# A change to a kernel

A Trainium2 kernel in raw Bass. Each change is traced through the code before it is run; then its result is given, and at the end why.

## The inputs

The reference program's inputs, by name, type and shape:

~~~text
L0_attn_x: float32 [1, 1024, 256]
L0_attn_w_qkv: float32 [256, 768]
L0_attn_w_out: float32 [256, 256]
L0_attn_decay_param: float32 [16]
L0_ffn_router_w: float32 [8, 256]
L0_ffn_w_gate_up: float32 [8, 256, 1024]
L0_ffn_w_down: float32 [8, 512, 256]
L0_ffn_shared_gate_up: float32 [256, 1024]
L0_ffn_shared_down: float32 [512, 256]
~~~

## The kernel

This version passes the check below. Parts that the changes do not touch are left out, as marked.

~~~python
from contextlib import ExitStack
import concourse.bass as bass
from concourse import mybir
ALU = mybir.AluOpType
ACT = mybir.ActivationFunctionType
AX = mybir.AxisListType
F32 = mybir.dt.float32
F32R = mybir.dt.float32r
BF16 = mybir.dt.bfloat16
I32 = mybir.dt.int32
P = 128
HEADS = 16
EPS_LN = 1e-5
EPS_DEN = 1e-6
SLOTS = 144
HS = SLOTS // 2
WARM = 14
def build(nc, x, w_qkv, w_out, decay_param, router_w, w_gate_up, w_down, shared_gate_up, shared_down, out):
    _, T, D = x.shape
    E, _, F2 = w_gate_up.shape
    F = F2 // 2
    NT = T // P
    KC = D // P
    FC = F // P
    NH = T // 512
    TH = NT // NH
    HC = HEADS // KC
    HD = D // HEADS
    TILES = (T + E * (SLOTS - 1)) // SLOTS
    STEPS = (T - 1) // SLOTS
    ROWS = (TILES + 3) * SLOTS
    x_rows = x.rearrange("a (i p) d -> p (a i) d", p=P)
    out_rows = out.rearrange("a (i p) d -> p (a i) d", p=P)
    sorted_rows = nc.dram_tensor("sorted_rows", (ROWS, D), F32, kind="Internal").ap()
    rden_rows = nc.dram_tensor("rden_rows", (NT * D, P), F32, kind="Internal").ap()
    den_rows = nc.dram_tensor("den_rows", (NT * HEADS, P), F32, kind="Internal").ap()
    with ExitStack() as ctx:
        def sb(name, shape, dt):
            return ctx.enter_context(nc.sbuf_tensor(name, shape, dt))
        def sem(name):
            return ctx.enter_context(nc.semaphore(name))
        ident = sb("ident", [P, P], F32)
        before = sb("before", [P, P], BF16)
        ones = sb("ones", [P, P], BF16)
        nothing = sb("nothing", [P, P], BF16)
        eps = sb("eps", [P, 1], F32)
        root_eps = sb("root_eps", [P, 1], F32)
        head_of = sb("head_of", [P, KC, HEADS], F32)
        head_r = sb("head_r", [P, KC, HEADS], F32R)
        spread = sb("spread", [HEADS, KC, P], F32)
        em = sb("em", [P, E], F32)
        em_int = sb("em_int", [P, E], I32)
        steps_int = sb("steps_int", [P, E, STEPS + 1], I32)
        steps = sb("steps", [P, E, STEPS + 1], F32)
        restart = sb("restart", [P, E, NT], F32)
        ones8 = sb("ones8", [P, E], F32)
        ZK = 16
        ZW = ROWS * D // P // ZK
        zeros = sb("zeros", [P, ZW], F32)
        x_sb = sb("x_sb", [P, NT, D], F32)
        xn = sb("xn", [P, NT, D], F32)
        bn = sb("bn", [P, NT, 6], F32)
        mv = sb("mv", [P, NT, 2], F32)
        ve = sb("ve", [P, NT], F32)
        sd = sb("sd", [P, NT], F32)
        rs = sb("rs", [P, NT], F32)
        rt = sb("rt", [P, NT], F32)
        rstd = sb("rstd", [P, NT], F32)
# ... lines 69 to 94 left out
        wout = sb("wout", [P, KC, D], F32)
        dec_h = sb("dec_h", [HEADS, 1], F32)
        dec_in = sb("dec_in", [HEADS, 1], F32)
        dec_e = sb("dec_e", [HEADS, 1], F32)
        dec_1 = sb("dec_1", [HEADS, 1], F32)
        decay = sb("decay", [P, KC], F32)
        ez = sb("ez", [P, 2, 512], F32)
        rz = sb("rz", [P, 2, 512], F32)
# ... lines 103 to 112 left out
        sdn = sb("sdn", [P, FC, D], F32)
        hT_hi = [sb(f"hT_hi{n}", [P, FC, 512], F32R) for n in range(NH)]
        hT_lo = [sb(f"hT_lo{n}", [P, FC, 512], F32R) for n in range(NH)]
        gu = [sb(f"gu{p}", [P, KC, F2], F32) for p in range(2)]
        dn = [sb(f"dn{p}", [P, FC, D], F32) for p in range(2)]
# ... lines 118 to 122 left out
        hr = early[:, 2 * D:2 * D + FC * SLOTS].rearrange("p (f s) -> p f s", f=FC)
        lrow = early[0:2 * E, 0:T].rearrange("p (n t) -> p n t", n=NH)
        second_hi = wqkv_hi[:, :, :].rearrange("p c n -> p (c n)")
        second_lo = wqkv_lo[:, :, :].rearrange("p c n -> p (c n)")
        sdn_hi = second_hi[:, 0:FC * D].rearrange("p (f d) -> p f d", f=FC)
        sdn_lo = second_lo[:, 0:FC * D].rearrange("p (f d) -> p f d", f=FC)
        wout_hi = second_hi[:, FC * D:(FC + KC) * D].rearrange("p (c d) -> p c d", c=KC)
        wout_lo = second_lo[:, FC * D:(FC + KC) * D].rearrange("p (c d) -> p c d", c=KC)
        h_sb = sgu[:, 0, :].rearrange("p (b t) -> p b t", b=2)
        den_h = sgu[0:HEADS, 1, :]
        qk_hi, qk_lo = att_hi, att_lo
        act_sb = rz
        silu_early = early[:, 2 * D:].rearrange("p (b t) -> p b t", b=2)
        def silu_of(k):
            return (act_sb if k == LAST else silu_early)[:, k % 2, :]
        rspread = ksum
        y_tok = q_sb[:, :, :].rearrange("p c (j d) -> p (c j) d", d=D)
        ps = ctx.enter_context(nc.psum_tensor("ps", [P, 8, 512], F32))
        ROUTE = 6
        logit_ps = ps[:, 7, 0:NT * 2 * E].rearrange("p (i h e) -> p e i h", h=2, e=E)
        rank_ps = ps[:, ROUTE, 128:128 + NT * E]
        count_ps = ps[:, ROUTE, 192:192 + NT * E]
        s_x = [sem(f"s_x{n}") for n in range(2 * NH)]
        s_router = sem("s_router")
        s_dec = sem("s_dec")
        s_decp = sem("s_decp")
        s_wk = sem("s_wk")
        s_wv = sem("s_wv")
        s_wq = sem("s_wq")
        s_wout = sem("s_wout")
        s_sgu = sem("s_sgu")
        s_sdn = sem("s_sdn")
        s_gu = [sem(f"s_gu{p}") for p in range(2)]
        s_dn = [sem(f"s_dn{p}") for p in range(2)]
        s_zero = sem("s_zero")
        s_const = sem("s_const")
        s_var = sem("s_var")
        s_sd = sem("s_sd")
        s_rstd = sem("s_rstd")
        s_xn = sem("s_xn")
        s_xna = sem("s_xna")
        s_xT = sem("s_xT")
        s_rT = sem("s_rT")
        s_rhi = sem("s_rhi")
# ... lines 167 to 185 left out
        s_wlq = sem("s_wlq")
        s_dece = sem("s_dece")
        s_dech = sem("s_dech")
        s_decay = sem("s_decay")
        s_relu = sem("s_relu")
        s_qkv = sem("s_qkv")
# ... lines 192 to 234 left out
        s_acc = sem("s_acc")
        s_sum = sem("s_sum")
        s_fin = sem("s_fin")
        s_out = sem("s_out")
        s_dve = sem("s_dve")
        block = ctx.enter_context(nc.Block())
        gu_dram = w_gate_up.rearrange("e (c p) n -> e p c n", p=P)
        dn_dram = w_down.rearrange("e (c p) n -> e p c n", p=P)
        LAST = NH * FC - 1
        gate_bank = [4, 0, 2, 4, 0, 2, 4, 2]
        den_bank = [6, 3]
        bank_user = {3: 0, 4: 1, 5: 2, 6: 3}
        def three(o, w_hi, w_lo, m_hi, m_lo, start, stop):
            nc.tensor.matmul(o, w_hi, m_hi, start=start, stop=False)
            nc.tensor.matmul(o, w_hi, m_lo, start=False, stop=False)
            return nc.tensor.matmul(o, w_lo, m_hi, start=False, stop=stop)
        @block.sync
        def _(sp):
            def x_load(n):
                two = slice(2 * n, 2 * n + 2)
                sp.dma_start(x_sb[:, two, :], x_rows[:, two, :]).then_inc(s_x[n], 16)
            def w_load(j, s_w):
                cols = slice(j * D, (j + 1) * D)
                sp.dma_start(wqkv[:, :, cols], w_qkv.rearrange("(c p) n -> p c n", p=P)[:, :, cols]).then_inc(s_w, 16)
            x_load(0)
            x_load(1)
            w_load(1, s_wk)
            sp.wait_ge(s_x[1], 16)
            w_load(2, s_wv)
            x_load(2)
            x_load(3)
            w_load(0, s_wq)
            sp.wait_ge(s_wq, 16)
            sp.dma_start(sgu[:, :, :], shared_gate_up.rearrange("(c p) n -> p c n", p=P)).then_inc(s_sgu, 16)
            sp.wait_ge(s_const, 1)
            sp.dma_start(sorted_rows.rearrange("r d -> (r d)").rearrange("(p k w) -> p k w", p=P, k=ZK),
                         zeros[:, :].unsqueeze(1).broadcast_to([P, ZK, ZW])).then_inc(s_zero, 16)
            sp.dma_start(sdn[:, :, :], shared_down.rearrange("(c p) n -> p c n", p=P)).then_inc(s_sdn, 16)
            sp.dma_start(wout[:, :, :], w_out.rearrange("(c p) n -> p c n", p=P)).then_inc(s_wout, 16)
            for e in range(2):
                sp.dma_start(gu[e][:, :, :], gu_dram[e]).then_inc(s_gu[e], 16)
                sp.dma_start(dn[e][:, :, :], dn_dram[e]).then_inc(s_dn[e], 16)
            ends = []
            def sorted_load(t):
                sp.dma_start(xg, sorted_rows[bass.ds(t * SLOTS + SLOTS, SLOTS), :].rearrange("(j p) d -> p j d", p=HS)).then_inc(s_xg, 16)
            def rows_of(e):
                ends.append(sp.value_load(plan[0:1, e:e + 1], min_val=e + 1, max_val=TILES))
                with sp.Fori(ends[e - 1] if e else 0, ends[e]) as t:
                    sp.wait_ge(s_xgT, t + 2)
                    sorted_load(t + 2)
            def refill(e):
                p = e % 2
                rows_of(e)
                done = ends[e]
                sp.wait_ge(s_gup, 2 * done)
                sp.dma_start(gu[p][:, :, :], gu_dram[e + 2]).then_inc(s_gu[p], 16)
                sp.wait_ge(s_down, done)
                sp.dma_start(dn[p][:, :, :], dn_dram[e + 2]).then_inc(s_dn[p], 16)
            sp.wait_ge(s_scatter, 16 * NT)
            sp.wait_ge(s_wlk, 1)
            sp.wait_ge(s_wlv, 1)
            sp.wait_ge(s_wlq, 1)
            sp.dma_start(xg, sorted_rows[SLOTS:2 * SLOTS, :].rearrange("(j p) d -> p j d", p=HS)).then_inc(s_xg0, 16)
            sp.wait_ge(s_plan, 1)
            sp.wait_ge(s_xgT, 1)
            sp.dma_start(xg, sorted_rows[2 * SLOTS:3 * SLOTS, :].rearrange("(j p) d -> p j d", p=HS)).then_inc(s_xg, 16)
            for e in range(E - 2):
                refill(e)
            for e in range(E - 2, E):
                rows_of(e)
            sp.wait_ge(s_xg, 16 * ends[7] + 16)
            for i in range(NT):
                sp.wait_ge(s_fin, i + 1)
                sp.dma_start(out_rows[:, i, :], x_sb[:, i, :]).then_inc(s_out, 16)
            sp.wait_ge(s_out, 16 * NT)
        @block.gpsimd
        def _(pool):
            pool.memset(eps[:, :], EPS_LN)
            pool.memset(zeros[:, :], 0.0).then_inc(s_const, 1)
            pool.memset(ident[:, :], 0.0).then_inc(s_const, 1)
            pool.memset(ones[:, :], 1.0).then_inc(s_const, 1)
            pool.memset(nothing[:, :], 0.0)
            pool.memset(head_of[:, :, :], 1.0).then_inc(s_const, 1)
            pool.memset(spread[:, :, :], 1.0).then_inc(s_const, 1)
            pool.wait_ge(s_const, 5)
            pool.affine_select(out=ident[:, :], in_=ident[:, :], compare_op=ALU.not_equal, fill=1.0,
# ... lines 321 to 323 left out
            pool.affine_select(out=head_of[:, :, :], in_=head_of[:, :, :], compare_op=ALU.is_ge, fill=0.0,
                               base=0, pattern=[[P, KC], [-HD, HEADS]], channel_multiplier=1).then_inc(s_const, 1)
            pool.affine_select(out=spread[:, :, :], in_=spread[:, :, :], compare_op=ALU.is_ge, fill=0.0,
                               base=0, pattern=[[P, KC], [1, P]], channel_multiplier=-HD).then_inc(s_const, 1)
            pool.wait_ge(s_const, 9)
            pool.affine_select(out=head_of[:, :, :], in_=head_of[:, :, :], compare_op=ALU.is_ge, fill=0.0,
                               base=HD - 1, pattern=[[-P, KC], [HD, HEADS]], channel_multiplier=-1).then_inc(s_const, 1)
            pool.affine_select(out=spread[:, :, :], in_=spread[:, :, :], compare_op=ALU.is_ge, fill=0.0,
                               base=HD - 1, pattern=[[-P, KC], [-1, P]], channel_multiplier=HD).then_inc(s_const, 1)
            pool.iota(em_int[:, :], pattern=[[1, E]], base=-E, channel_multiplier=0).then_inc(s_const, 1)
# ... lines 334 to 351 left out
            for i in range(NT):
                pool.wait_ge(s_xs, i + 1)
                pool.indirect_dma_start(sorted_rows, bass.IndirectOffsetOnAxis(ap=slot_row[:, i:i + 1], axis=0),
                                        xn[:, i, :], None).then_inc(s_scatter, 16)
            pool.wait_ge(s_plan, 1)
            total = pool.value_load(plan[0:1, E - 1:E], min_val=E, max_val=TILES)
# ... lines 358 to 362 left out
            pool.wait_ge(s_qkv_sum, KC)
            pool.wait_ge(s_ystore, 16 * total + 32)
            pool.sem_inc(s_stored, 1)
            pool.wait_ge(s_stored, 1)
            for i in range(NT):
                pool.indirect_dma_start(y_tok[:, i, :], None, sorted_rows,
                                        bass.IndirectOffsetOnAxis(ap=slot_row[:, i:i + 1], axis=0)).then_inc(s_gather[i], 16)
            for i in range(NT):
                pool.wait_ge(s_gather[i], 16)
        @block.scalar
        def _(act):
            A = nc.scalar.activation
            def norm(n):
                act.wait_ge(s_rstd, n + 1)
                for i in range(n * TH + 3, (n + 1) * TH):
                    A(xn[:, i, :], x_sb[:, i, :], ACT.Identity, scale=rstd[:, i:i + 1], bias=shift[:, i:i + 1]).then_inc(s_xna, 1)
            def x_hi(n):
                for c in range(KC):
                    act.wait_ge(s_xT, n * KC + c + 1)
                    A(xT_hi[:, c, n * 512:(n + 1) * 512], ps[:, 4 + c, :], ACT.Copy).then_inc(s_xhi, 1)
            act.dma_start(router[:, :], router_w).then_inc(s_router, 16)
            act.dma_start(dec_in[:, :], decay_param.rearrange("(h o) -> h o", o=1)).then_inc(s_dec, 16)
            act.wait_ge(s_const, 1)
            A(root_eps[:, :], eps[:, :], ACT.Sqrt)
            act.wait_ge(s_var, 1)
            A(sd[:, 0:TH], mv[:, 0:TH, 1], ACT.Sqrt, bias=eps[:, 0:1]).then_inc(s_sd, 1)
            act.wait_ge(s_wk, 16)
            A(wqkv_hi[:, :, D:2 * D], wqkv[:, :, D:2 * D], ACT.Copy).then_inc(s_whk, 1)
            norm(0)
            act.wait_ge(s_rT, 1)
            A(rT[:, :, 0, :], ps[:, 7, 0:KC * E].rearrange("p (c e) -> p c e", e=E), ACT.Copy).then_inc(s_rhi, 1)
            x_hi(0)
            act.wait_ge(s_wv, 16)
            A(wqkv_hi[:, :, 2 * D:3 * D], wqkv[:, :, 2 * D:3 * D], ACT.Copy).then_inc(s_whv, 1)
            act.wait_ge(s_wq, 16)
            A(wqkv_hi[:, :, 0:D], wqkv[:, :, 0:D], ACT.Copy).then_inc(s_whq, 1)
            act.wait_ge(s_var, 2)
            A(sd[:, TH:NT], mv[:, TH:NT, 1], ACT.Sqrt, bias=eps[:, 0:1]).then_inc(s_sd, 1)
            act.wait_ge(s_dec, 16)
            A(dec_e[:, :], dec_in[:, :], ACT.Exp, scale=-1.0).then_inc(s_dece, 1)
            norm(1)
            x_hi(1)
            def scale_tokens(tiles):
                act.wait_ge(s_xT, NH * KC)
                act.wait_ge(s_slot, 1)
                for i in tiles:
                    A(xn[:, i, :], xn[:, i, :], ACT.Identity, scale=gate[:, i:i + 1]).then_inc(s_xs, 1)
            for a in range(2 * NH):
                for j, t in ((0, 3 * a), (1, 3 * a + 2)):
                    act.wait_ge(s_qkv, t + 1)
                    if a >= 1:
                        act.wait_ge((s_k, s_q)[j], a)
                    A(rz[:, j, :], ps[:, t % 4, :], ACT.Relu, scale=-1.0).then_inc(s_relu, 1)
                    act.wait_ge(s_relu, 2 * a + j + 1)
                    A(ez[:, j, :], rz[:, j, :], ACT.Exp, scale=-1.0).then_inc(s_er, 1)
                    if t == 2:
                        act.wait_ge(s_wlk, 1)
                        act.wait_ge(s_wlv, 1)
                        act.wait_ge(s_wlq, 1)
                        act.wait_ge(s_lrow, NH)
                        A(lrow[:, 1, :], ps[0:2 * E, ROUTE, :], ACT.Copy).then_inc(s_lcopy, 1)
                    if t in (2, 5):
# ... lines 425 to 427 left out
                    if t == 5:
                        act.wait_ge(s_top, 1)
                        A(gexp[:, :], top[:, :], ACT.Exp, scale=-1.0).then_inc(s_gexp, 1)
                    if t in (8, 9):
                        scale_tokens({8: range(0, 3), 9: range(3, NT)}[t])
            def sorted_copy(done, bank):
                act.wait_ge(s_xgT, done)
                A(xgT[:, :, :], ps[:, bank, 0:KC * SLOTS].rearrange("p (c s) -> p c s", c=KC), ACT.Copy).then_inc(s_xgc, 1)
            def hidden_hi(k):
                act.wait_ge(s_sh, k + 1)
                A(hT_hi[k // FC][:, k % FC, :], h_sb[:, k % 2, :], ACT.Copy).then_inc(s_shh, 1)
            def qk_high(n):
                act.wait_ge(s_qk, KC * (n + 1))
                for c in range(KC):
                    A(qk_hi[:, c, n * 512:(n + 1) * 512], ksum[:, c, n * 512:(n + 1) * 512], ACT.Copy).then_inc(s_qkh, 1)
            def gate_silu(k):
                act.wait_ge(s_sg, 2 * k + 1)
                if k >= 2:
                    act.wait_ge(s_sh, k - 1)
                A(silu_of(k), ps[:, gate_bank[k], :], ACT.Silu).then_inc(s_ss, 1)
# ... lines 448 to 464 left out
            def expert_tile(t):
                for h in range(2):
                    act.wait_ge(s_gup, 2 * t + (h + 1))
                    A(act_sb[:, h, 0:2 * SLOTS], ps[:, 2 * h, 0:2 * SLOTS], ACT.Silu).then_inc(s_silu, 1)
                sorted_copy(t + 2, 4)
                act.wait_ge(s_down, t + 1)
                A(yT[:, :, :], ps[:, 5:7, 0:SLOTS], ACT.Copy).then_inc(s_yT, 1)
            def den_copy(n):
                act.wait_ge(s_den, n + 1)
                A(den_h[:, n * 512:(n + 1) * 512], ps[0:HEADS, den_bank[n], :], ACT.Copy).then_inc(s_denc, 1)
            den_copy(0)
            den_copy(1)
            hidden_hi(LAST - 1)
            act.wait_ge(s_denc, NH)
            act.dma_start(den_rows.rearrange("(i h) t -> h i t", h=HEADS), den_h.rearrange("h (i t) -> h i t", t=P)).then_inc(s_denst, 16)
            expert_tile(0)
# ... lines 481 to 494 left out
                act.wait_ge(s_att, c + 1)
                A(att_hi[:, c, :], kvsum[:, c, :], ACT.Copy).then_inc(s_atth, 1)
            expert_tile(6)
            with act.Fori(E - 1, total) as t:
                expert_tile(t)
            gate_silu(LAST)
            hidden_hi(LAST)
        @block.vector
        def _(dve):
            steps_done = [0]
            def mark(ins):
                steps_done[0] += 1
                ins.then_inc(s_dve, 1)
                return steps_done[0]
            def need(step):
                dve.wait_ge(s_dve, step)
            def link(ins):
                need(mark(ins))
            V = nc.vector
            def statistics(i):
                if i % 2 == 0:
                    dve.wait_ge(s_x[i // 2], 16)
                return V.bn_stats(bn[:, i, :], x_sb[:, i, :])
            def variances(n):
                for i in range(n * TH, (n + 1) * TH):
                    ins = V.bn_aggr(mv[:, i, :], bn[:, i, :])
                ins.then_inc(s_var, 1)
                dve.wait_ge(s_var, n + 1)
                h = slice(n * TH, (n + 1) * TH)
                V.tensor_scalar(ve[:, h], mv[:, h, 1], EPS_LN, None, ALU.add)
            def normalise(n):
                h = slice(n * TH, (n + 1) * TH)
                dve.wait_ge(s_sd, n + 1)
                link(V.reciprocal(rs[:, h], sd[:, h]))
                link(V.scalar_tensor_tensor(rt[:, h], rs[:, h], -0.5, rs[:, h], ALU.mult, ALU.mult))
                link(V.tensor_tensor(rt[:, h], rt[:, h], ve[:, h], ALU.mult))
                link(V.scalar_tensor_tensor(rstd[:, h], rt[:, h], 1.5, rs[:, h], ALU.add, ALU.mult))
                V.scalar_tensor_tensor(shift[:, h], mv[:, h, 0], -1.0, rstd[:, h], ALU.mult, ALU.mult).then_inc(s_rstd, 1)
                for i in range(n * TH, n * TH + 3):
                    V.tensor_scalar(xn[:, i, :], x_sb[:, i, :], mv[:, i, 0:1], rstd[:, i:i + 1], ALU.subtract, ALU.mult).then_inc(s_xn, 1)
            def x_lo(n):
                cols = slice(n * 512, (n + 1) * 512)
                for c in range(KC):
                    dve.wait_ge(s_xhi, 2 * n + c + 1)
                    V.tensor_tensor(xT_lo[:, c, cols], ps[:, 4 + c, :], xT_hi[:, c, cols].bitcast(F32), ALU.subtract).then_inc(s_xlo, 1)
            def w_lo(j):
                cols = slice(j * D, (j + 1) * D)
                return V.tensor_tensor(wqkv_lo[:, :, cols], wqkv[:, :, cols], wqkv_hi[:, :, cols].bitcast(F32), ALU.subtract)
            em_b = em[:, :].unsqueeze(2).broadcast_to([P, E, NT])
            flat = "p e i -> p (e i)"
            def choose():
                dve.wait_ge(s_logit, 1)
                link(V.tensor_reduce(logits[:, :, :], logit_ps, AX.X, ALU.add))
                V.tensor_reduce(top[:, :], logits[:, :, :].rearrange("p e i -> p i e"), AX.X, ALU.max).then_inc(s_top, 1)
                dve.wait_ge(s_top, 1)
                link(V.tensor_tensor(is_top[:, :, :], logits[:, :, :], top[:, :].unsqueeze(1).broadcast_to([P, E, NT]), ALU.is_equal))
                dve.wait_ge(s_const, 19)
                link(V.tensor_tensor(cand[:, :, :], is_top[:, :, :], em_b, ALU.mult))
                link(V.tensor_reduce(first[:, :], cand[:, :, :].rearrange("p e i -> p i e"), AX.X, ALU.min))
                V.tensor_tensor(chosen[:, :, :], em_b, first[:, :].unsqueeze(1).broadcast_to([P, E, NT]), ALU.is_equal).then_inc(s_chosen, 1)
            def place():
                dve.wait_ge(s_rank, 1)
                up = mark(V.tensor_tensor_scan(upto[:, :, :].rearrange(flat), restart[:, :, :].rearrange(flat), count_ps, 0.0, ALU.mult, ALU.add))
                dve.wait_ge(s_gexp, 1)
                one = mark(V.tensor_scalar(gone[:, :], gexp[:, :], 1.0, None, ALU.add))
                need(up)
                more = mark(V.tensor_tensor(over[:, :, :], upto[:, :, NT - 1:NT].broadcast_to([P, E, STEPS + 1]), steps[:, :, :], ALU.is_gt))
                at = mark(V.tensor_tensor(pos[:, :, :].rearrange(flat), upto[:, :, :].rearrange(flat), rank_ps, ALU.add))
                need(more)
                own = mark(V.tensor_reduce(tiles_of[:, :], over[:, :, :], AX.X, ALU.add))
                need(one)
                V.reciprocal(gate[:, :], gone[:, :])
                need(own)
                link(V.tensor_tensor_scan(tiles_upto[:, :], ones8[:, :], tiles_of[:, :], 0.0, ALU.mult, ALU.add))
                link(V.tensor_tensor(base[:, :], tiles_upto[:, :], tiles_of[:, :], ALU.subtract))
                need(at)
                link(V.scalar_tensor_tensor(pos[:, :, :], base[:, :].unsqueeze(2).broadcast_to([P, E, NT]), float(SLOTS), pos[:, :, :], ALU.mult, ALU.add))
                link(V.tensor_tensor(pos[:, :, :], pos[:, :, :], chosen[:, :, :], ALU.mult))
                link(V.tensor_reduce(slot[:, :], pos[:, :, :].rearrange("p e i -> p i e"), AX.X, ALU.add))
                V.tensor_scalar(slot_row[:, :], slot[:, :], float(SLOTS), None, ALU.add).then_inc(s_slot, 1)
                V.tensor_copy(plan[:, :], tiles_upto[0:1, :]).then_inc(s_plan, 1)
            for i in range(TH):
                ins = statistics(i)
            link(ins)
            variances(0)
            normalise(0)
            dve.wait_ge(s_whk, 1)
            w_lo(1).then_inc(s_wlk, 1)
            for i in range(TH, TH + 2):
                statistics(i)
            x_lo(0)
            dve.wait_ge(s_rhi, 1)
            V.tensor_tensor(rT[:, :, 1, :], ps[:, 7, 0:KC * E].rearrange("p (c e) -> p c e", e=E),
                            rT[:, :, 0, :].bitcast(F32), ALU.subtract).then_inc(s_rlo, 1)
            dve.wait_ge(s_whv, 1)
            w_lo(2).then_inc(s_wlv, 1)
            for i in range(TH + 2, NT):
                ins = statistics(i)
            link(ins)
            variances(1)
            normalise(1)
            dve.wait_ge(s_dece, 1)
            link(V.tensor_scalar(dec_1[:, :], dec_e[:, :], 1.0, None, ALU.add))
            V.reciprocal(dec_h[:, :], dec_1[:, :]).then_inc(s_dech, 1)
            dve.wait_ge(s_wlk, 1)
            dve.wait_ge(s_wlv, 1)
            dve.wait_ge(s_wlq, 1)
            dve.wait_ge(s_lrow, 1)
            V.tensor_copy(lrow[:, 0, :], ps[0:2 * E, ROUTE, :]).then_inc(s_lcopy, 1)
            x_lo(1)
            def half(a):
                return a % 2, slice(a // 2 * 512, (a // 2 + 1) * 512)
            def k_scan(a):
                c, cols = half(a)
                dve.wait_ge(s_kv, a + 1)
                dve.wait_ge(s_decay, 1)
                if a >= KC:
                    dve.wait_ge(s_ks, a - KC + 1)
                V.tensor_tensor_scan(ksum[:, c, cols], decay[:, c:c + 1].broadcast_to([P, 512]), ksum[:, c, cols],
                                     ksum[:, c, cols.start - 1:cols.start] if a >= KC else 0.0, ALU.mult, ALU.add).then_inc(s_ks, 1)
            for a in range(2 * NH):
                c, cols = half(a)
                dve.wait_ge(s_er, 2 * a + 1)
                V.scalar_tensor_tensor(ksum[:, c, cols], ps[:, (3 * a) % 4, :], 1.0, ez[:, 0, :], ALU.add, ALU.max).then_inc(s_k, 1)
                dve.wait_ge(s_qkv, 3 * a + 2)
                dve.wait_ge(s_k, a + 1)
                V.tensor_tensor(kvsum[:, c, cols], ksum[:, c, cols], ps[:, (3 * a + 1) % 4, :], ALU.mult).then_inc(s_kv, 1)
                if a == 2 * NH - 1:
                    k_scan(0)
                dve.wait_ge(s_er, 2 * a + 2)
                V.scalar_tensor_tensor(q_sb[:, c, cols], ps[:, (3 * a + 2) % 4, :], 1.0, ez[:, 1, :], ALU.add, ALU.max).then_inc(s_q, 1)
                if a == 0:
                    choose()
                if a == 1:
                    place()
                if a == KC:
                    for h in range(KC):
                        dve.wait_ge(s_shi, h + 1)
                        V.tensor_tensor(sgu_lo[:, h, :], sgu[:, h, :], sgu_hi[:, h, :].bitcast(F32), ALU.subtract).then_inc(s_slo, 1)
                    dve.wait_ge(s_decp, 1)
                    V.tensor_copy(decay[:, :], ps[:, 7, 256:256 + KC]).then_inc(s_decay, 1)
            k_scan(1)
            def kv_scan(a):
                c, cols = half(a)
                dve.wait_ge(s_kv, a + 1)
                if a >= KC:
                    dve.wait_ge(s_kvs, a - KC + 1)
                V.tensor_tensor_scan(kvsum[:, c, cols], decay[:, c:c + 1].broadcast_to([P, 512]), kvsum[:, c, cols],
                                     kvsum[:, c, cols.start - 1:cols.start] if a >= KC else 0.0, ALU.mult, ALU.add).then_inc(s_kvs, 1)
            def q_ksum(a):
                c, cols = half(a)
                dve.wait_ge(s_ks, 2 * NH)
                dve.wait_ge(s_q, a + 1)
                V.tensor_tensor(ksum[:, c, cols], q_sb[:, c, cols], ksum[:, c, cols], ALU.mult).then_inc(s_qk, 1)
            def qk_low(n):
                cols = slice(n * 512, (n + 1) * 512)
                for c in range(KC):
                    dve.wait_ge(s_qkh, n * KC + c + 1)
                    V.tensor_tensor(qk_lo[:, c, cols], ksum[:, c, cols], qk_hi[:, c, cols].bitcast(F32), ALU.subtract).then_inc(s_qkl, 1)
            def hidden_lo(k):
                dve.wait_ge(s_shh, k + 1)
                V.tensor_tensor(hT_lo[k // FC][:, k % FC, :], h_sb[:, k % 2, :], hT_hi[k // FC][:, k % FC, :].bitcast(F32), ALU.subtract).then_inc(s_shl, 1)
            def hidden(k):
                dve.wait_ge(s_ss, k + 1)
                dve.wait_ge(s_sg, 2 * k + 2)
                if k >= 2:
                    dve.wait_ge(s_shl, k - 1)
                V.tensor_tensor(h_sb[:, k % 2, :], silu_of(k), ps[:, gate_bank[k] + 1, :], ALU.mult).then_inc(s_sh, 1)
            dve.wait_ge(s_slo, KC)
            dve.wait_ge(s_plan, 1)
            for k in range(LAST):
                hidden(k)
                if k < 2:
                    k_scan(k + 2)
                elif k < 4:
                    q_ksum(2 * (k - 2))
                    q_ksum(2 * (k - 2) + 1)
                elif k < 6:
                    qk_low(k - 4)
                else:
                    total = dve.value_load(plan[0:1, E - 1:E], min_val=E, max_val=TILES)
                if k >= 1:
                    hidden_lo(k - 1)
            hidden_lo(LAST - 1)
            def rows_copy(t):
                dve.wait_ge(s_yback, t + 1)
                dve.wait_ge(s_ystore, 16 * t + 16)
                V.tensor_copy(yrow[:, :, :].rearrange("p j d -> p (j d)"), ps[0:HS, 7, :]).then_inc(s_yrow, 1)
            def expert_tile(t):
                for h in range(2):
                    dve.wait_ge(s_silu, 2 * t + (h + 1))
                    V.tensor_tensor(hr[:, 2 * h:2 * h + 2, :].rearrange("p f s -> p (f s)"), act_sb[:, h, 0:2 * SLOTS],
                                    ps[:, 2 * h + 1, 0:2 * SLOTS], ALU.mult).then_inc(s_hr, 1)
                    if h == 0:
                        rows_copy(t)
            expert_tile(0)
            kv_scan(0)
            kv_scan(1)
            expert_tile(1)
            dve.wait_ge(s_denld, 16)
            link(V.tensor_scalar(den[:, :], den[:, :], EPS_DEN, None, ALU.max))
            V.reciprocal(rden[:, :], den[:, :]).then_inc(s_rden, 1)
            kv_scan(2)
            expert_tile(2)
            kv_scan(3)
            dve.wait_ge(s_phi, 2)
            V.tensor_tensor(sdn_lo, sdn[:, :, :], sdn_hi.bitcast(F32), ALU.subtract).then_inc(s_plo, 1)
            expert_tile(3)
            for c in range(KC):
                dve.wait_ge(s_kvs, 2 * NH)
                V.tensor_tensor(kvsum[:, c, :], q_sb[:, c, :], kvsum[:, c, :], ALU.mult).then_inc(s_qkv_sum, 1)
            V.tensor_tensor(wout_lo, wout[:, :, :], wout_hi.bitcast(F32), ALU.subtract).then_inc(s_plo, 1)
            expert_tile(4)
            expert_tile(5)
            dve.wait_ge(s_spread, 16 * KC)
# ... lines 710 to 716 left out
            with dve.Fori(E - 1, total) as t:
                expert_tile(t)
            rows_copy(total)
            hidden(LAST)
            hidden_lo(LAST)
            for i in range(NT + TH):
                if i < NT:
                    dve.wait_ge(s_gather[i], 16)
                    V.tensor_tensor(x_sb[:, i, :], x_sb[:, i, :], y_tok[:, i, :], ALU.add).then_inc(s_sum, 1)
                if i >= TH:
                    dve.wait_ge(s_acc, i - TH + 1)
                    dve.wait_ge(s_sum, i - TH + 1)
                    V.tensor_tensor(x_sb[:, i - TH, :], x_sb[:, i - TH, :], ps[:, i - TH, 0:D], ALU.add).then_inc(s_fin, 1)
        @block.tensor
        def _(pe):
            mm = nc.tensor.matmul
            tr = nc.tensor.transpose
            def transpose_tokens(n):
                if n:
                    pe.wait_ge(s_xlo, 2)
                for c in range(KC):
                    for j in (0, 3, 1, 2):
                        if c == 0:
                            if j == 3:
                                pe.wait_ge(s_xna, n + 1)
                            else:
                                pe.wait_ge(s_xn, 3 * n + j + 1)
                        ins = tr(ps[:, 4 + c, j * P:(j + 1) * P], xn[:, n * TH + j, c * P:(c + 1) * P], ident[:, :])
                    ins.then_inc(s_xT, 1)
            def router_logits(n):
                pe.wait_ge(s_rlo, 1)
                if n:
                    pe.wait_ge(s_lcopy, 1)
                cols = slice(n * 512, (n + 1) * 512)
                both = ps[0:2 * E, ROUTE, :]
                pe.wait_ge(s_xhi, 2 * n + 2)
                for c in range(KC):
                    mm(both, rT[:, c, :, :].rearrange("p h e -> p (h e)"), xT_hi[:, c, cols], start=(c == 0), stop=False, skip_group_check=True)
                for c in range(KC):
                    pe.wait_ge(s_xlo, 2 * n + c + 1)
                    ins = mm(both[0:E, :], rT[:, c, 0, :], xT_lo[:, c, cols], start=False, stop=(c == KC - 1), skip_group_check=True)
                ins.then_inc(s_lrow, 1)
            def transpose_logits():
                pe.wait_ge(s_lcopy, NH)
                for i in range(NT):
                    n, j = i // TH, i % TH
                    ins = tr(ps[:, 7, i * 2 * E:(i + 1) * 2 * E], lrow[:, n, j * P:(j + 1) * P], ident[0:2 * E, 0:2 * E])
                ins.then_inc(s_logit, 1)
            def ranks():
                pe.wait_ge(s_chosen, 1)
                pick = chosen[:, :, :].rearrange("p e i -> p (e i)")
                mm(rank_ps, before[:, :], pick, start=True, stop=True)
                mm(count_ps, ones[:, :], pick, start=True, stop=True).then_inc(s_rank, 1)
            def qkv_tile(t):
                a, j = t // 3, (1, 2, 0)[t % 3]
                n, c = a // 2, a % 2
                if t == 0:
                    pe.wait_ge(s_whk, 1)
                elif t < 3:
                    pe.wait_ge((s_whv, s_whq)[t - 1], 1)
                if t:
                    pe.wait_ge(s_xlo, 2 * n + 2)
                if t >= 4:
                    u = t - 4
                    pe.wait_ge((s_k, s_kv, s_q)[u % 3], u // 3 + 1)
                rows = slice(n * 512, (n + 1) * 512)
                cols = slice(j * D + c * P, j * D + (c + 1) * P)
                o = ps[:, t % 4, :]
                def hi_hi():
                    for kc in range(KC):
                        if t == 0:
                            pe.wait_ge(s_xhi, kc + 1)
                        mm(o, wqkv_hi[:, kc, cols], xT_hi[:, kc, rows], start=(kc == 0), stop=False)
                def hi_lo(last):
                    for kc in range(KC):
                        if t == 0:
                            pe.wait_ge(s_xlo, kc + 1)
                        ins = mm(o, wqkv_hi[:, kc, cols], xT_lo[:, kc, rows], start=False, stop=last and kc == KC - 1)
                    return ins
                def lo_hi(last):
                    if t < 3:
                        pe.wait_ge((s_wlk, s_wlv, s_wlq)[t], 1)
                    for kc in range(KC):
                        ins = mm(o, wqkv_lo[:, kc, cols], xT_hi[:, kc, rows], start=False, stop=last and kc == KC - 1)
                    return ins
                hi_hi()
                if t == 0:
                    lo_hi(False)
                    ins = hi_lo(True)
                else:
                    hi_lo(False)
                    ins = lo_hi(True)
                ins.then_inc(s_qkv, 1)
            def shared_tile(k, u):
# ... lines 811 to 829 left out
            def denominators(n):
                cols = slice(n * 512, (n + 1) * 512)
                pe.wait_ge(s_qkl, KC * (n + 1))
                o = ps[0:HEADS, den_bank[n], :]
                for c in range(KC):
                    mm(o, head_r[:, c, :], qk_hi[:, c, cols], start=(c == 0), stop=False)
                    ins = mm(o, head_r[:, c, :], qk_lo[:, c, cols], start=False, stop=(c == KC - 1))
                ins.then_inc(s_den, 1)
            def transpose_sorted(bank, s_load, loaded):
                pe.wait_ge(s_load, loaded)
                for c in range(KC):
                    for j in range(2):
                        col = c * SLOTS + j * HS
                        ins = tr(ps[:, bank, col:col + HS], xg[:, j, c * P:(c + 1) * P], ident[0:HS, 0:HS])
                ins.then_inc(s_xgT, 1)
            def transpose_back(copied):
                pe.wait_ge(s_yT, copied)
                for c in range(KC):
                    for j in range(2):
                        ins = tr(ps[0:HS, 7, j * D + c * P:j * D + (c + 1) * P], yT[:, c, j * HS:(j + 1) * HS], ident[:, :])
                ins.then_inc(s_yback, 1)
            pe.wait_ge(s_const, 3)
            with pe.Fori(0, WARM) as _i:
                mm(ps[:, 0, :], ones[:, :], ones[:, :].unsqueeze(1).broadcast_to([P, 4, P]), start=True, stop=True)
            pe.wait_ge(s_const, 11)
            pe.wait_ge(s_router, 16)
            for c in range(KC):
                ins = tr(ps[:, 7, c * E:(c + 1) * E], router[:, c * P:(c + 1) * P], ident[0:E, 0:E])
            ins.then_inc(s_rT, 1)
            transpose_tokens(0)
            for t in range(3):
                qkv_tile(t)
            router_logits(0)
            transpose_tokens(1)
            qkv_tile(3)
            router_logits(1)
            qkv_tile(4)
            transpose_logits()
            qkv_tile(5)
            qkv_tile(6)
            ranks()
            pe.wait_ge(s_dech, 1)
            for c in range(KC):
                ins = mm(ps[:, 7, 256 + c:257 + c], spread[:, c, :], dec_h[:, :], start=True, stop=True)
            ins.then_inc(s_decp, 1)
            for t in range(7, 12):
                qkv_tile(t)
            ends = []
            def read_end():
                e = len(ends)
                ends.append(pe.value_load(plan[0:1, e:e + 1], min_val=e + 1, max_val=TILES))
            pe.wait_ge(s_plan, 1)
            for k in range(LAST):
                for u in range(2):
                    shared_tile(k, u)
                    if len(ends) < E:
                        read_end()
            pe.wait_ge(s_sh, LAST - 1)
            for n in range(NH):
                denominators(n)
            for e in range(E):
                p = e % 2
                pe.wait_ge(s_gu[p], 16 * (e // 2) + 16)
                with pe.Fori(ends[e - 1] if e else 0, ends[e]) as t:
                    pe.wait_ge(s_xgc, t + 1)
                    for h in range(2):
                        if e == 0 and h == 1:
                            pe.wait_ge(s_denc, NH)
                        for u in range(2):
                            for f in (2 * h, 2 * h + 1):
                                for kc in range(KC):
                                    col = u * F + f * P
                                    ins = mm(ps[:, 2 * h + u, (f % 2) * SLOTS:(f % 2 + 1) * SLOTS],
                                             gu[p][:, kc, col:col + P], xgT[:, kc, :], start=(kc == 0), stop=(kc == KC - 1))
                        ins.then_inc(s_gup, 1)
# ... lines 905 to 911 left out
                    for h in range(2):
                        pe.wait_ge(s_hr, 2 * t + (h + 1))
                        for c in range(KC):
                            for f in (2 * h, 2 * h + 1):
                                ins = mm(ps[:, 5 + c, 0:SLOTS], dn[p][:, f, c * P:(c + 1) * P], hr[:, f, :],
                                         start=(f == 0), stop=(f == FC - 1))
                    ins.then_inc(s_down, 1)
            total = ends[E - 1]
            def shared_down(i, fs):
                n, rows = i // TH, slice(i % TH * P, (i % TH + 1) * P)
                for f in fs:
                    three(ps[:, i, 0:D], hT_hi[n][:, f, rows], hT_lo[n][:, f, rows], sdn_hi[:, f, :], sdn_lo[:, f, :], f == 0, False)
            def attention_out(i):
                rows = slice(i * P, (i + 1) * P)
                for c in range(KC):
                    ins = three(ps[:, i, 0:D], att_hi[:, c, rows], att_lo[:, c, rows], wout_hi[:, c, :], wout_lo[:, c, :], False, c == KC - 1)
                ins.then_inc(s_acc, 1)
# ... lines 929 to 932 left out
            for i in range(NT):
                if i == 2:
                    pe.wait_ge(s_sh, NH * FC)
                if i == 4:
                    pe.wait_ge(s_shl, NH * FC)
                    pe.wait_ge(s_xgc, total + 1)
                if i == 7:
# ... lines 940 to 945 left out
_INS = ['L0_attn_x', 'L0_attn_w_qkv', 'L0_attn_w_out', 'L0_attn_decay_param', 'L0_ffn_router_w', 'L0_ffn_w_gate_up',
        'L0_ffn_w_down', 'L0_ffn_shared_gate_up', 'L0_ffn_shared_down']
_OUTS = [((1, 1024, 256), 'float32')]
def kernel(**inputs):
# ... lines 950 to 955 left out
    for name in _INS:
        a = _np.ascontiguousarray(inputs[name])
        arrays[f"in_{name}_dram"] = a
        args.append(nc.dram_tensor(f"in_{name}_dram", a.shape, _mybir.dt.from_np(a.dtype), kind="ExternalInput").ap())
    for i, (shape, dtype) in enumerate(_OUTS):
        dt = _mybir.dt.from_np(_np.dtype(dtype))
        args.append(nc.dram_tensor(f"out_{i}_dram", shape, dt, kind="ExternalOutput").ap())
    build(nc, *args)
    r = _run(nc, [arrays], core_ids=[0])
    return r.results[0]["out_0_dram"]
~~~

## The check

Each version is built for the chip and then run in the instruction-level simulator with its race detector on. The run must end, and the outputs must be finite and agree with the reference within bounds. A version can fail by a data race, a semaphore race, a deadlock, NaN or inf, wrong values, a read of memory that it has not written, or a refusal by the build. The simulator fills memory that was never written with NaN and refuses most reads of bytes that still belong to an earlier tile.

## Change 1, to the kernel above

~~~diff
--- before.py
+++ after.py
@@ -45,6 +45,7 @@
         nothing = sb("nothing", [P, P], BF16)
         eps = sb("eps", [P, 1], F32)
         root_eps = sb("root_eps", [P, 1], F32)
+        exp_eps = sb("exp_eps", [P, 1], F32)
         head_of = sb("head_of", [P, KC, HEADS], F32)
         head_r = sb("head_r", [P, KC, HEADS], F32R)
         spread = sb("spread", [HEADS, KC, P], F32)
@@ -142,7 +143,8 @@
         logit_ps = ps[:, 7, 0:NT * 2 * E].rearrange("p (i h e) -> p e i h", h=2, e=E)
         rank_ps = ps[:, ROUTE, 128:128 + NT * E]
         count_ps = ps[:, ROUTE, 192:192 + NT * E]
-        s_x = [sem(f"s_x{n}") for n in range(2 * NH)]
+        s_xt = [sem(f"s_xt{i}") for i in range(TH)]
+        s_x = [sem(f"s_x{n}") for n in range(TH // 2, 2 * NH)]
         s_router = sem("s_router")
         s_dec = sem("s_dec")
         s_decp = sem("s_decp")
@@ -252,14 +254,15 @@
         def _(sp):
             def x_load(n):
                 two = slice(2 * n, 2 * n + 2)
-                sp.dma_start(x_sb[:, two, :], x_rows[:, two, :]).then_inc(s_x[n], 16)
+                sp.dma_start(x_sb[:, two, :], x_rows[:, two, :]).then_inc(s_x[n - TH // 2], 16)
             def w_load(j, s_w):
                 cols = slice(j * D, (j + 1) * D)
                 sp.dma_start(wqkv[:, :, cols], w_qkv.rearrange("(c p) n -> p c n", p=P)[:, :, cols]).then_inc(s_w, 16)
-            x_load(0)
-            x_load(1)
+            for i in range(0, TH, 2):
+                sp.dma_start(x_sb[:, i, :], x_rows[:, i, :]).then_inc(s_xt[i], 16)
             w_load(1, s_wk)
-            sp.wait_ge(s_x[1], 16)
+            sp.wait_ge(s_xt[TH - 2], 16)
+            sp.wait_ge(s_xt[TH - 1], 16)
             w_load(2, s_wv)
             x_load(2)
             x_load(3)
@@ -380,8 +383,12 @@
                 for c in range(KC):
                     act.wait_ge(s_xT, n * KC + c + 1)
                     A(xT_hi[:, c, n * 512:(n + 1) * 512], ps[:, 4 + c, :], ACT.Copy).then_inc(s_xhi, 1)
+            act.dma_start(x_sb[:, 1, :], x_rows[:, 1, :]).then_inc(s_xt[1], 16)
+            act.dma_start(dec_in[:, :], decay_param.rearrange("(h o) -> h o", o=1)).then_inc(s_dec, 16)
+            act.dma_start(x_sb[:, 3, :], x_rows[:, 3, :]).then_inc(s_xt[3], 16)
             act.dma_start(router[:, :], router_w).then_inc(s_router, 16)
-            act.dma_start(dec_in[:, :], decay_param.rearrange("(h o) -> h o", o=1)).then_inc(s_dec, 16)
+            act.wait_ge(s_dec, 16)
+            A(dec_e[:, :], dec_in[:, :], ACT.Exp, scale=-1.0).then_inc(s_dece, 1)
             act.wait_ge(s_const, 1)
             A(root_eps[:, :], eps[:, :], ACT.Sqrt)
             act.wait_ge(s_var, 1)
@@ -398,8 +405,7 @@
             A(wqkv_hi[:, :, 0:D], wqkv[:, :, 0:D], ACT.Copy).then_inc(s_whq, 1)
             act.wait_ge(s_var, 2)
             A(sd[:, TH:NT], mv[:, TH:NT, 1], ACT.Sqrt, bias=eps[:, 0:1]).then_inc(s_sd, 1)
-            act.wait_ge(s_dec, 16)
-            A(dec_e[:, :], dec_in[:, :], ACT.Exp, scale=-1.0).then_inc(s_dece, 1)
+            A(exp_eps[:, :], eps[:, :], ACT.Exp)
             norm(1)
             x_hi(1)
             def scale_tokens(tiles):
@@ -512,12 +518,16 @@
                 need(mark(ins))
             V = nc.vector
             def statistics(i):
-                if i % 2 == 0:
-                    dve.wait_ge(s_x[i // 2], 16)
+                if i < TH:
+                    dve.wait_ge(s_xt[i], 16)
+                elif i % 2 == 0:
+                    dve.wait_ge(s_x[(i - TH) // 2], 16)
                 return V.bn_stats(bn[:, i, :], x_sb[:, i, :])
-            def variances(n):
-                for i in range(n * TH, (n + 1) * TH):
-                    ins = V.bn_aggr(mv[:, i, :], bn[:, i, :])
+            def aggregate(i):
+                return V.bn_aggr(mv[:, i, :], bn[:, i, :])
+            def variances(n, tiles):
+                for i in tiles:
+                    ins = aggregate(i)
                 ins.then_inc(s_var, 1)
                 dve.wait_ge(s_var, n + 1)
                 h = slice(n * TH, (n + 1) * TH)
@@ -574,10 +584,17 @@
                 V.tensor_scalar(slot_row[:, :], slot[:, :], float(SLOTS), None, ALU.add).then_inc(s_slot, 1)
                 V.tensor_copy(plan[:, :], tiles_upto[0:1, :]).then_inc(s_plan, 1)
             for i in range(TH):
-                ins = statistics(i)
-            link(ins)
-            variances(0)
+                here = mark(statistics(i))
+                if i:
+                    need(last)
+                    aggregate(i - 1)
+                last = here
+            need(last)
+            variances(0, [TH - 1])
             normalise(0)
+            dve.wait_ge(s_dece, 1)
+            link(V.tensor_scalar(dec_1[:, :], dec_e[:, :], 1.0, None, ALU.add))
+            V.reciprocal(dec_h[:, :], dec_1[:, :]).then_inc(s_dech, 1)
             dve.wait_ge(s_whk, 1)
             w_lo(1).then_inc(s_wlk, 1)
             for i in range(TH, TH + 2):
@@ -591,11 +608,8 @@
             for i in range(TH + 2, NT):
                 ins = statistics(i)
             link(ins)
-            variances(1)
+            variances(1, range(TH, NT))
             normalise(1)
-            dve.wait_ge(s_dece, 1)
-            link(V.tensor_scalar(dec_1[:, :], dec_e[:, :], 1.0, None, ALU.add))
-            V.reciprocal(dec_h[:, :], dec_1[:, :]).then_inc(s_dech, 1)
             dve.wait_ge(s_wlk, 1)
             dve.wait_ge(s_wlv, 1)
             dve.wait_ge(s_wlq, 1)
@@ -685,8 +699,7 @@
                     dve.wait_ge(s_silu, 2 * t + (h + 1))
                     V.tensor_tensor(hr[:, 2 * h:2 * h + 2, :].rearrange("p f s -> p (f s)"), act_sb[:, h, 0:2 * SLOTS],
                                     ps[:, 2 * h + 1, 0:2 * SLOTS], ALU.mult).then_inc(s_hr, 1)
-                    if h == 0:
-                        rows_copy(t)
+                rows_copy(t)
             expert_tile(0)
             kv_scan(0)
             kv_scan(1)
@@ -857,6 +870,10 @@
                 ins = tr(ps[:, 7, c * E:(c + 1) * E], router[:, c * P:(c + 1) * P], ident[0:E, 0:E])
             ins.then_inc(s_rT, 1)
             transpose_tokens(0)
+            pe.wait_ge(s_dech, 1)
+            for c in range(KC):
+                ins = mm(ps[:, 7, 256 + c:257 + c], spread[:, c, :], dec_h[:, :], start=True, stop=True)
+            ins.then_inc(s_decp, 1)
             for t in range(3):
                 qkv_tile(t)
             router_logits(0)
@@ -868,10 +885,6 @@
             qkv_tile(5)
             qkv_tile(6)
             ranks()
-            pe.wait_ge(s_dech, 1)
-            for c in range(KC):
-                ins = mm(ps[:, 7, 256 + c:257 + c], spread[:, c, :], dec_h[:, :], start=True, stop=True)
-            ins.then_inc(s_decp, 1)
             for t in range(7, 12):
                 qkv_tile(t)
             ends = []
~~~

### Trace

1. The hunks in order.
   - New `exp_eps`, 4 bytes a partition.
   - `s_xt[0..3]` is added and `s_x` shrinks to 2 entries.
   - SP loads x tiles 0 and 2 singly and waits on `s_xt[2]` and `s_xt[3]`.
   - ACT issues loads of x tiles 1 and 3, then runs the decay `Exp` first.
   - A dummy `Exp` into `exp_eps` stands where the decay `Exp` was.
   - `statistics`/`variances` interleave `bn_aggr` with `bn_stats`.
   - DVE computes `dec_1`, `dec_h` after `normalise(0)`.
   - `rows_copy(t)` moves from after h=0 to after h=1 (bank 7).
   - The PE decay matmuls into `ps[:, 7, 256:258]` move from after `ranks()` to after `transpose_tokens(0)`.

2. x loads and semaphore indices. T=1024, so NT=8, NH=2, TH=4. `range(TH // 2, 2 * NH)` is 2..3, giving two semaphores. `x_load(2)` and `x_load(3)` use indices 0 and 1. `statistics(4)` waits `s_x[0]`, `statistics(6)` waits `s_x[1]`, and 5 and 7 follow on the same queue. Tiles 0, 2 (SP) and 1, 3 (ACT) have one semaphore each, raised once to 16, so no increment of one load can satisfy another's wait. Every tile of `x_sb` has a writer before `bn_stats`.

3. ACT order. `A(dec_e..., ACT.Exp)` waits `s_dec` 16, which its own earlier DMA issue feeds. It reads no constant tile. `A(exp_eps[:, :], eps[:, :], ACT.Exp)` comes after `act.wait_ge(s_const, 1)`; `eps` was memset before `zeros`, whose increment is that 1. Nobody reads `exp_eps`. The operands are legal for ScalarE.

4. Statistics on DVE: does each `bn_aggr` see its finished `bn_stats`? Trip i=0 marks step 1; i=1 marks step 2, then `need(last)` is 1 and aggregate(0) runs. At i=3 step 4 is marked, `need` is 3, aggregate(2) runs. Then `need(4)` and `variances(0, [3])`. All four `mv` rows are written by DVE before the `s_var` increment on the last one, with DVE a strict FIFO. `variances(1, range(4, 8))` keeps its `link(ins)`. This place is sound.

5. Decay chain. DVE waits `s_dece` 1 (ACT, early), links `dec_1`, then increments `s_dech`. ACT's `Exp` does not depend on DVE, and PE's `pe.wait_ge(s_dech, 1)` depends only on `normalise(0)` and that chain, so no cycle forms. `spread`: `s_const` reaches 9 before its second select, which is the 11th increment; PE waited 11 before the router transposes. `dec_h` is [16,1] against `spread` [16,128]: legal.

6. Bank 7 around the new matmuls: who else touches it? PE writes `ps[:, 7, c*E:(c+1)*E]` (columns 0..15), then `s_rT`. ACT reads it: `A(rT[:, :, 0, :], ps[:, 7, 0:KC * E]...)`, incrementing `s_rhi`. DVE reads it again: `V.tensor_tensor(rT[:, :, 1, :], ps[:, 7, 0:KC * E]..., )`, incrementing `s_rlo`. The new decay matmuls write columns 256 and 257 of the same bank across all 128 partitions.

7. Is any order forced between those reads and the matmuls? On PE, the preceding waits are `s_xn`, `s_xna` 1 and `s_dech` 1. `s_xna` is incremented in `norm(0)`, which ACT runs before the rT copy, so it says nothing about that copy. `s_dech` is incremented by DVE before `w_lo(1)`, `x_lo(0)` and the rlo read, so it says nothing about that read either. In the other direction, ACT waits `s_rT` (PE, earlier) and DVE waits `s_rhi`; `s_xhi` follows `s_xT`, from transposes issued before the matmuls. Neither engine waits `s_decp` there. PE's `pe.wait_ge(s_rlo, 1)` sits in `router_logits(0)`, three qkv tiles later.

8. Did the old place have that order? There the matmuls came after `router_logits` (`s_rlo`), and `ranks()` waited `s_chosen`, which follows DVE's read of `logit_ps`. So the move drops both rT orderings. The columns are disjoint, so the rT bytes survive; however, the Trainium skill's PSUM page says a TensorE write and a ScalarE or VectorE read of one bank and quadrant collide whatever the columns, and that the guard must be by bank. The pairs PE/ACT and PE/DVE in bank 7 are unordered: a bank conflict. On likely timing the ACT copy is short and seven transposes remain on PE after `s_xna`, so actual overlap is not certain; the missing order is.

9. Later life of columns 256..257: `transpose_logits` writes columns 0..127, and clearing written bits leaves data. DVE reads them at a=2 after `s_decp`, after `choose()`. The value arrives intact; `s_decay` still gates `k_scan`.

10. `rows_copy`: before, DVE order in tile t was hr0, copy, hr1. PE's wait on `s_hr` 2t+2 therefore implied that the read of `ps[0:HS, 7, :]` was over. Now the order is hr0, hr1, copy, so `s_hr` 2t+2 comes before the copy. PE then does the down projection, `s_down` t+1, ACT increments `s_yT`, and `transpose_back` writes bank 7 with only `pe.wait_ge(s_yT, copied)` printed.

11. For t=0: rows_copy(0) may wait on `s_ystore` 16 while PE goes on to tile 1 and its next write of bank 7, on the same columns. A wait on `s_yrow` could stand in lines 905 to 911, which are left out, and the call itself is there too. This cannot be settled; it is a second suspect of the same class, with overlapping bytes. Deadlock by the move: hr1 needs `s_silu` 2t+2, from `s_gup`, printed before the hidden lines, so no printed cycle appears.

12. Weighing: loads, statistics, constants and decay values hold. Step 7's unordered use of bank 7 is visible in printed lines and comes first, in the prologue; step 11's is later and depends on unseen lines. Doubt remains over whether the detector counts disjoint columns. The forecast is a data race, by PSUM bank conflict between the early decay matmuls and the reads of the transposed router.

Verdict before the run: it fails with a data race (chance of passing: 27 in 100).

### Result

The version failed with a data race.

~~~text
PsumBankConflict: PSUM bank conflict (core 0): PE WRITE(ps) and the earlier Activation READ(ps) both use PSUM bank 7, partitions 0-31, and nothing orders them: the earlier instruction is Activation instruction #10 and engine PE is only synchronized with Activation instructions through #9.
Prior Instruction I-526 : ACT Activation wait:S[s_rT]>=1 out=[dt.float32r@rT_set:[[32, 128], [16, 2], [1, 8]]] in=[dt.float32@ps_set+3584:[[4096, 128], [1, 16]], 0, 1, 0] func=ActivationFunctionType.Copy  update:S[s_rhi]++1
Current Instruction I-1189 :  PE Matmult wait:S[s_dech]>=1 out=[dt.float32@ps_set+3840:[[4096, 128], [1, 1]]] in=[dt.float32@dec_h_set:[[1, 16], [1, 1]], dt.float32@spread_set:[[256, 16], [1, 128]]] start_tensor_calc=True stop_tensor_calc=True tile_size=(32, 128) tile_position=(0, 0) 
~~~

## Trying a fix

Steps 6 and 7 found this fault: Activation #10 (I-526) is the rT copy, I-1189 the decay matmul behind `s_dech`; both use bank 7. This repair puts `s_rlo` first, which follows `s_rhi`; `router_logits(0)` already waits it. Step 10's dropped order gets a `s_yrow` wait, in case the omitted lines hold none.

~~~diff
--- before.py
+++ after.py
@@ -871,11 +871,11 @@
             ins.then_inc(s_rT, 1)
             transpose_tokens(0)
+            for t in range(3):
+                qkv_tile(t)
+            router_logits(0)
             pe.wait_ge(s_dech, 1)
             for c in range(KC):
                 ins = mm(ps[:, 7, 256 + c:257 + c], spread[:, c, :], dec_h[:, :], start=True, stop=True)
             ins.then_inc(s_decp, 1)
-            for t in range(3):
-                qkv_tile(t)
-            router_logits(0)
             transpose_tokens(1)
             qkv_tile(3)
@@ -930,4 +930,5 @@
                                          start=(f == 0), stop=(f == FC - 1))
                     ins.then_inc(s_down, 1)
+                    pe.wait_ge(s_yrow, t + 1)
             total = ends[E - 1]
             def shared_down(i, fs):
~~~

The decay matmuls now follow PE's `s_rlo` wait, hence both reads of the transposed router, and still stand before `transpose_logits` and `ranks`. The wait for `s_yrow` at `t + 1` counts no row copy after `rows_copy(t)`, an order the kernel had before, so no cycle is expected. The risk is an uncounted increment of `s_yrow` in omitted lines, or another order that the moved row copy used to give. Both seem less likely than a pass. Chance of passing: 84 in 100.

The patched version passed the check.

The run confirms that the bank 7 conflict is gone; the patched version was not run on a chip. Moving the matmuls behind `router_logits(0)` cures it, giving up their place before `qkv_tile(0)`; by the printed lines a `s_rlo` wait there would also serve, though that was not run. The `s_yrow` wait guesses at left-out lines and was not tested alone. For bank 7 a wait just before the next `transpose_back` would be enough.

## Why change 1 failed

The PSUM page sets the rule: TensorE's write and another engine's read must be ordered by bank and 32-partition quadrant, whatever the columns. In the passing kernel the matmuls followed `router_logits`, whose `pe.wait_ge(s_rlo, 1)` comes after both readers, since DVE waits `s_rhi` before its own read.

On a chip the PSUM page gives `PSUM_COLLISION` and wrong read data if the accesses overlap in time. Nothing excludes that here, though no chip run shows it.

The trace in hindsight. The forecast was right. Step 7 decided it, and step 8 supplied the lost `s_rlo` order and the bank rule. The result settles step 12's doubt: disjoint columns of one bank do count. Step 7's DVE pair is unnamed: the message prints the ACT pair alone. Steps 10 and 11, on `rows_copy`, rested on left-out lines. The patched version keeps that move but adds a `s_yrow` wait. Step 5's count of `s_const` also leaned partly on left-out selects.

To carry over. When a TensorE write into a shared PSUM bank is moved, list every other engine's access to that bank in the quadrants it writes, whatever the columns, and find the wait that orders each one at the new place; a move to an earlier place loses the waits that it passes.
